# A change to a kernel

A Trainium2 kernel in Tile for eight cores. Each change is traced through the code before it is run; then its result is given, and at the end why.

## The inputs

From the reference program:

~~~python
kernel_name = 'mk_conv_attn_hybrid_d2_conv_nchw512_r4_58bc52'
~~~

The reference program's inputs, by name, type and shape, before any split over the cores:

~~~text
x: bfloat16 [16, 128, 32, 32]
L0_conv_W1: bfloat16 [8, 8, 16]
L0_conv_W2: bfloat16 [8, 16, 8]
L0_conv_M1: bfloat16 [8, 8]
L0_conv_M2: bfloat16 [8, 8]
L1_attn_W_qkv: bfloat16 [128, 512]
L1_attn_W_out: bfloat16 [256, 128]
L1_attn_b_out: bfloat16 [128]
L1_ffn_w1: bfloat16 [8, 128, 256]
L1_ffn_b1: bfloat16 [8, 256]
L1_ffn_w2: bfloat16 [8, 256, 128]
L1_ffn_b2: bfloat16 [8, 128]
L1_ffn_wg: bfloat16 [128, 8]
L1_ffn_bg: bfloat16 [8]
~~~

## The kernel

This version passes the check below. Lines that stand in the diff are not repeated here, as marked.

~~~python
import math
from collections import deque
import numpy as np
import ml_dtypes
from concourse import bass, mybir
from concourse.kernels.custom_comms.mesh import tile_mesh_allgather_device
BF = mybir.dt.bfloat16
F32 = mybir.dt.float32
A = mybir.AluOpType
F = mybir.ActivationFunctionType
X = mybir.AxisListType.X
bf16 = ml_dtypes.bfloat16
def input_shard_spec():
    return {"x": (("core_a", "core_b", "hbm"), None, None, None)}
def _dct():
    NS = 8
    mx = [0, 0, 1, -1, 0, 3, 0, 2]
    my = [0, 1, 0, -1, 3, 0, 2, 0]
    def basis(L, freq):
        pos = np.arange(L)
        r = np.cos(np.pi * freq * (pos + 0.5) / L) / np.sqrt(L)
        return r * np.sqrt(2.0) if freq != 0 else r
    w = np.zeros((128, 32, 32), np.float32)
    for i, (u, v) in enumerate(zip(mx, my)):
        w[i * 16:(i + 1) * 16] = np.outer(basis(32, u), basis(32, v)).astype(np.float32)
    return w.reshape(128, 1024)
def _consts():
    w = _dct()
# ... lines 29 to 124 stand in the diff
    tp = [sb([128, 8, 128], name=f"t{b}") for b in range(2)]
# ... lines 126 to 174 stand in the diff
        V.tensor_copy(out=wqk[:, 2:4, :, 0:16], in_=wqkv[:, 128:256].rearrange("c (g h d) -> c g h d", g=2, h=4))
        V.tensor_copy(out=wvt[:, 0:128], in_=wqkv[:, 256:384])
        pt = gen(BF)
        T.transpose(pt[:, 0:128], wqkv[:, 384:512], ident)
        wtT = sb([128, 128], name="wtT")
        V.tensor_copy(out=wtT[:], in_=pt[:, 0:128])
        pt2 = gen()
# ... lines 182 to 206 stand in the diff
        return PW.tile(shape, dt, name=name, bufs=bufs)
    def gate(b):
        xb = xt[b]
# ... lines 210 to 215 stand in the diff
        junk = small([128, 1024], BF, name="gjunk", bufs=1)
# ... lines 217 to 249 stand in the diff
        V.scalar_tensor_tensor(out=sg[:, 6:7], in0=sg[:, 4:5], scalar=va[:, 2:3], in1=sg[:, 5:6], op0=A.mult, op1=A.mult)
        ab = small([128, 2], name="gab")
        V.tensor_scalar(out=ab[:, 0:1], in0=sg[:, 6:7], scalar1=1.0, scalar2=None, op0=A.add)
        V.scalar_tensor_tensor(out=ab[:, 1:2], in0=sg[:, 6:7], scalar=-1.0, in1=gm[:, 0:1], op0=A.mult, op1=A.mult)
# ... lines 254 to 273 stand in the diff
            T.matmul(ps2[:, j:j + 1], sq[:, j * 128:(j + 1) * 128], ones1[:], start=True, stop=True)
        lg = None
        if route:
            for j in range(nb):
# ... lines 278 to 323 stand in the diff
                T.transpose(pt[:, o:o + 128], accs[g][:, j * 128:(j + 1) * 128], ident)
        pv = pt[:].rearrange("p (g j h z) -> p g j h z", g=2, j=4, h=4)
        rc = small([128, 2, 4, 4], name="rc")
        V.reciprocal(out=rc[:, :, 0:nb, :], in_=pv[:, :, 0:nb, :, 16])
        o1 = PW.tile([128, 4, 2, 4, 16], BF, name="o1")
# ... lines 329 to 341 stand in the diff
        for j in js:
            lo, hi = max(ib0, j - 1, 0), min(ib1, j + 2, 8)
            bd, org = (band["first"], 0) if j == 0 else (band["last"], 6) if j == 7 else (band["mid"], j - 1)
# ... lines 345 to 355 stand in the diff
            V.max(out=m8[:, j, :], in_=lg[:, j, :])
        dl = small([128, 4, 8], name="dl")
# ... lines 358 to 364 stand in the diff
        V.reduce_sum(out=sm[:, 0, 0:nb], in_=mk[:, 0:nb], axis=X)
        V.reciprocal(out=sm[:, 1, 0:nb], in_=sm[:, 0, 0:nb])
        cp = cpad[idx % 2]
# ... lines 368 to 414 stand in the diff
        yield from experts(b, i0, n, idx, res)
    def send(b, i0, n, yo, idx):
        every = PW.tile([128, 8, 512], BF, name="every")
        with tc.collective(replica_groups=[list(range(8))], shared_outs=[every[:]], sems=1) as cc:
            (recv,) = cc.sems
            inc = cc.remote_dma_broadcast_einops(every[:, :, 0:n], yo[:, 0:n], remote_sem=recv, repeat="R p f -> S p R f")
            cc.wait_inc(recv, inc, acquire=[every[:]])
# ... lines 422 to 471 stand in the diff
        for i in range(max(len(u["kbs"]) for u, _ in batch)):
            for u, r in batch:
                if i < len(u["kbs"]):
                    b, g, n, i0, kb = u["b"], u["g"], u["n"], u["i0"], u["kbs"][i]
                    T.matmul(u["sc"][r][:, i * n:(i + 1) * n], kp[b][g][r * 32:r * 32 + 32, kb * 128:(kb + 1) * 128],
                             qp[b][g][r * 32:r * 32 + 32, i0:i0 + n], start=True, stop=True, tile_position=(r * 32, 0))
    def ex(u, r):
        if "pt" not in u:
            u["pt"] = PP.tile([128, 4, 512], BF, name="pt")
        S.activation(out=u["pt"][:, r, :], in_=u["sc"][r][:], func=F.Exp)
    accs_of = {}
    cur = {}
    def pv(u):
        b, g, n = u["b"], u["g"], u["n"]
        if u["first"]:
            cur["acc"] = PA.tile([128, 512], F32, name="acc")
        acc = cur["acc"]
        for i, kb in enumerate(u["kbs"]):
            for r in range(4):
                T.matmul(acc[r * 32:(r + 1) * 32, 0:n], vst[b][:, kb, g * 4 + r, :], u["pt"][:, r, i * n:(i + 1) * n],
                         start=(kb == 0), stop=(kb == 7), tile_position=(0, r * 32))
# ... lines 493 to 516 stand in the diff
        j = 0
        while npv < len(units):
            t = (3 * j - 2) * EXP
# ... lines 520 to 540 stand in the diff
~~~

## The check

Each version is built for the chip and then run in the instruction-level simulator with its race detector on. The run must end, and the outputs must be finite and agree with the reference within bounds. A version can fail by a data race, a semaphore race, a deadlock, NaN or inf, wrong values, a read of memory that it has not written, or a refusal by the build. The simulator fills memory that was never written with NaN and refuses most reads of bytes that still belong to an earlier tile. Tile gives a tile its slot at its first write; tiles of one tag take their slots in the order in which the code first writes them, while other ready work may be reordered; a deadlock over slots is found when the kernel is built.

## Change 1, to the kernel above

~~~diff
--- before.py
+++ after.py
@@ -29,96 +29,95 @@
     i = np.arange(1024)
     a = np.exp(-np.abs(i[:, None] - i[None, :]) / math.e)
     an = a / a.sum(-1)[:, None]
-    first = an[0:128, 0:256]
-    mid = an[128:256, 0:384]
-    last = an[896:1024, 768:1024]
-    cent = np.eye(128) - 1.0 / 128
-    ident = np.eye(128)
-    cb = np.concatenate([cent, ident, first, mid, last], 1).astype(bf16)
-    cf = np.zeros((128, 448), np.float32)
     p = np.arange(128)
+    m1 = p[:, None] // 16 == np.arange(64)[None, :] // 8
+    m2 = np.zeros((128, 128))
+    m2[0:64] = np.arange(64)[:, None] // 8 == p[None, :] // 16
+    sel = p[:, None] == p[None, :] // 16
+    cb = np.concatenate([m1, m2, np.eye(128) - 1.0 / 128, np.eye(128), sel], 1).astype(bf16)
+    bands = np.concatenate([an[0:128, 0:256], an[128:256, 0:384], an[896:1024, 768:1024]], 1).astype(bf16)
+    cf = np.zeros((128, 132), np.float32)
     cf[:, 0:128] = (p[:, None] // 4 == p[None, :] // 4) * 0.25
     cf[:, 128] = w.sum(-1)
     cf[:, 129] = (p % 32 == 16)
-    cf[0:8, 130:258] = (p[None, :] // 16 == np.arange(8)[:, None]) * 1.0
-    cf[0:64, 258:386] = (p[None, :] // 16 == np.arange(64)[:, None] // 8) * 1.0
-    cf[:, 386:394] = 1.0 / 128
-    return w.astype(bf16), cb, cf
+    return w.astype(bf16), cb, bands, cf
 def kernel(tc, ins, outs):
     nc = tc.nc
     out = outs[0]
-    dct_np, cb_np, cf_np = _consts()
+    dct_np, cb_np, bands_np, cf_np = _consts()
     dct_d = nc.inline_tensor(dct_np, name="kc_dct")
     cb_d = nc.inline_tensor(cb_np, name="kc_cb")
+    bands_d = nc.inline_tensor(bands_np, name="kc_bands")
     cf_d = nc.inline_tensor(cf_np, name="kc_cf")
     from contextlib import ExitStack
     es = ExitStack()
     P1 = es.enter_context(tc.sbuf_pool(name="p1", bufs=1))
     PW = es.enter_context(tc.sbuf_pool(name="pw", bufs=2))
-    PP = es.enter_context(tc.sbuf_pool(name="pp", bufs=4))
+    PP = es.enter_context(tc.sbuf_pool(name="pp", bufs=6))
     PS = es.enter_context(tc.psum_pool(name="psc", bufs=5))
     PA = es.enter_context(tc.psum_pool(name="pacc", bufs=1))
     PG = [es.enter_context(tc.psum_pool(name=f"pg{i}", bufs=1)) for i in range(2)]
-    state = {"tail": False, "now": 0.0}
+    state = {"tail": True, "now": 0.0, "dve": 0.0, "mine": [], "pe": 0}
     bank_free = [0.0, 0.0]
     def sb(shape, dt=BF, name=None):
         return P1.tile(shape, dt, name=name)
-    def gen(dt=F32, hold=1300.0):
+    def gen(dt=F32, hold=False):
         shape = [128, 512 if dt == F32 else 1024]
         if state["tail"]:
             return PS.tile(shape, dt, name="sct" if dt == F32 else "sctb", tag="sc")
         i = 0 if bank_free[0] <= bank_free[1] else 1
-        bank_free[i] = state["now"] + hold
+        bank_free[i] = 1e9
+        if not hold:
+            state["mine"].append(i)
         state["last"] = i
         return PG[i].tile(shape, dt, name=f"gen{i}" if dt == F32 else f"genb{i}", tag=f"gen{i}")
     V, S, G, T = nc.vector, nc.scalar, nc.gpsimd, nc.tensor
-    xt = []
-    for b in range(2):
-        t = sb([128, 1024], name=f"x{b}")
-        xt.append(t)
-    xin = ins["x"]
-    nc.sync.dma_start(out=xt[0][:], in_=xin[0].rearrange("c h w -> c (h w)"))
+    xt = [sb([128, 1024], name=f"x{b}") for b in range(2)]
+    xin = ins["x"].rearrange("b c h w -> b c (h w)")
     dctw = sb([128, 1024], name="dctw")
-    nc.scalar.dma_start(out=dctw[:], in_=dct_d[:, :])
-    cf = sb([128, 448], F32, name="cf")
-    nc.sync.dma_start(out=cf[:], in_=cf_d[:, :])
+    cf = sb([128, 132], F32, name="cf")
+    cb = sb([128, 576], name="cb")
     w1n = sb([64, 16], name="w1n")
-    nc.sync.dma_start(out=w1n[:], in_=ins["L0_conv_W1"].rearrange("g o c -> (g o) c"))
     w2n = sb([128, 8], name="w2n")
-    nc.sync.dma_start(out=w2n[:], in_=ins["L0_conv_W2"].rearrange("g c o -> (g c) o"))
     m1t = sb([8, 8], name="m1t")
-    m2n = sb([8, 8], name="m2n")
-    with nc.allow_non_contiguous_dma(reason="8x8 transposed weight"):
-        nc.sync.dma_start(out=m1t[:], in_=ins["L0_conv_M1"].rearrange("o g -> g o"))
-    nc.sync.dma_start(out=m2n[:], in_=ins["L0_conv_M2"][:, :])
-    cb = sb([128, 1152], name="cb")
-    nc.scalar.dma_start(out=cb[:], in_=cb_d[:, :])
-    cent, ident = cb[:, 0:128], cb[:, 128:256]
-    band = {"first": cb[:, 256:512], "mid": cb[:, 512:896], "last": cb[:, 896:1152]}
+    m2t = sb([8, 8], name="m2t")
     wqkv = sb([128, 512], name="wqkv")
-    nc.scalar.dma_start(out=wqkv[:], in_=ins["L1_attn_W_qkv"][:, :])
     wo = sb([128, 2, 128], name="wo")
-    wsrc = ins["L1_attn_W_out"].rearrange("(h t d) o -> t h d o", h=8, t=2)
-    for t_ in range(2):
-        for h in range(8):
-            nc.gpsimd.dma_start(out=wo[h * 16:(h + 1) * 16, t_, :], in_=wsrc[t_, h])
-    nc.sync.dma_start(out=xt[1][:], in_=xin[1].rearrange("c h w -> c (h w)"))
+    bands = sb([128, 896], name="bands")
     bo = sb([128, 1], name="bo")
-    nc.sync.dma_start(out=bo[:], in_=ins["L1_attn_b_out"][:].rearrange("(c u) -> c u", u=1))
     w1 = sb([128, 8, 256], name="w1")
-    nc.sync.dma_start(out=w1[:], in_=ins["L1_ffn_w1"].rearrange("e d f -> d e f"))
     w2 = sb([128, 8, 2, 128], name="w2")
-    nc.sync.dma_start(out=w2[:], in_=ins["L1_ffn_w2"].rearrange("e (t f) d -> f e t d", t=2))
     b1 = sb([128, 8, 2], name="b1")
     b2t = sb([128, 8], name="b2t")
     wgn = sb([128, 8], name="wgn")
-    nc.sync.dma_start(out=wgn[:], in_=ins["L1_ffn_wg"][:, :])
     bgb = sb([128, 8], name="bgb")
-    nc.sync.dma_start(out=bgb[:], in_=ins["L1_ffn_bg"][:].partition_broadcast(128))
-    with nc.allow_non_contiguous_dma(reason="small transposed biases"):
+    with nc.allow_non_contiguous_dma(reason="small transposed weights"):
+        nc.sync.dma_start(out=xt[0][:, 0:512], in_=xin[0][:, 0:512])
+        nc.scalar.dma_start(out=xt[0][:, 512:1024], in_=xin[0][:, 512:1024])
+        nc.sync.dma_start(out=dctw[:], in_=dct_d[:, :])
+        nc.scalar.dma_start(out=cf[:], in_=cf_d[:, :])
+        S.preload_act_table_set("natural_log_exp_and_others")
+        nc.sync.dma_start(out=cb[:], in_=cb_d[:, :])
+        nc.scalar.dma_start(out=w2n[:], in_=ins["L0_conv_W2"].rearrange("g c o -> (g c) o"))
+        nc.sync.dma_start(out=w1n[:], in_=ins["L0_conv_W1"].rearrange("g o c -> (g o) c"))
+        nc.scalar.dma_start(out=m2t[:], in_=ins["L0_conv_M2"].rearrange("o g -> g o"))
+        nc.scalar.dma_start(out=m1t[:], in_=ins["L0_conv_M1"].rearrange("o g -> g o"))
+        nc.sync.dma_start(out=wqkv[:], in_=ins["L1_attn_W_qkv"][:, :])
+        wsrc = ins["L1_attn_W_out"].rearrange("(h t d) o -> t h d o", h=8, t=2)
+        for t_ in range(2):
+            nc.sync.dma_start(out=wo[:, t_, :], in_=wsrc[t_])
+        nc.sync.dma_start(out=xt[1][:], in_=xin[1])
+        nc.sync.dma_start(out=bands[:], in_=bands_d[:, :])
+        nc.sync.dma_start(out=bo[:], in_=ins["L1_attn_b_out"][:].rearrange("(c u) -> c u", u=1))
+        nc.sync.dma_start(out=w1[:], in_=ins["L1_ffn_w1"].rearrange("e d f -> d e f"))
+        nc.sync.dma_start(out=w2[:], in_=ins["L1_ffn_w2"].rearrange("e (t f) d -> f e t d", t=2))
+        nc.sync.dma_start(out=wgn[:], in_=ins["L1_ffn_wg"][:, :])
+        nc.sync.dma_start(out=bgb[:], in_=ins["L1_ffn_bg"][:].partition_broadcast(128))
         nc.sync.dma_start(out=b1[:], in_=ins["L1_ffn_b1"].rearrange("e (t f) -> f e t", t=2))
         nc.sync.dma_start(out=b2t[:], in_=ins["L1_ffn_b2"].rearrange("e d -> d e"))
-    S.preload_act_table_set("natural_log_exp_and_others")
+    mask1, mask2, cent, ident = cb[:, 0:64], cb[0:64, 64:192], cb[:, 192:320], cb[:, 320:448]
+    sel = cb[0:8, 448:576]
+    band = {"first": bands[:, 0:256], "mid": bands[:, 256:640], "last": bands[:, 640:896]}
     qp = [[sb([128, 1024], name=f"q{b}{g}") for g in range(2)] for b in range(2)]
     kp = [[sb([128, 1024], name=f"k{b}{g}") for g in range(2)] for b in range(2)]
     vst = [sb([128, 8, 8, 32], name=f"v{b}") for b in range(2)]
@@ -126,49 +125,33 @@
     wqk = sb([128, 4, 4, 32], name="wqk")
     wvt = sb([128, 256], name="wvt")
     cpad = [sb([128, 2, 4, 4, 32], name=f"cpad{i}") for i in range(2)]
+    epsg = sb([128, 1], F32, name="epsg")
+    V.memset(epsg[:], 1e-5)
+    ones1 = sb([128, 1], name="ones1")
+    V.memset(ones1[:], 1.0 / 128)
     G.memset(wqk[:], 0.0)
-    for b in range(2):
-        G.memset(vst[b][:, :, :, 16:32], 1.0)
+    G.memset(vst[0][:, :, :, 16:32], 1.0)
+    gw = sb([128, 72], name="gw")
+    gw1, gm1 = gw[:, 0:64], gw[:, 64:72]
+    gw2 = sb([64, 128], name="gw2")
+    gm2 = sb([8, 128], name="gm2")
+    e1 = sb([64, 128], name="e1")
+    e2 = sb([128, 64], name="e2")
+    G.tensor_tensor(out=e1[:].rearrange("p (g c) -> p g c", g=8), in0=w1n[:].unsqueeze(1).to_broadcast([64, 8, 16]),
+                    in1=mask2.rearrange("p (g c) -> p g c", g=8), op=A.mult)
+    G.tensor_tensor(out=e2[:].rearrange("p (g o) -> p g o", g=8), in0=w2n[:].unsqueeze(1).to_broadcast([128, 8, 8]),
+                    in1=mask1.rearrange("p (g o) -> p g o", g=8), op=A.mult)
+    psw = gen()
+    T.matmul(psw[:, 0:64], e1[:], ident[0:64, 0:64], start=True, stop=True)
+    T.matmul(psw[:, 64:72], sel, m1t[:], start=True, stop=True)
+    T.matmul(psw[0:64, 128:256], e2[:], ident, start=True, stop=True)
+    S.copy(out=gw[:], in_=psw[:, 0:72])
+    S.copy(out=gw2[:], in_=psw[0:64, 128:256])
+    G.tensor_scalar(out=gm2[:].rearrange("p (g c) -> p g c", g=8), in0=m2t[:].unsqueeze(2).to_broadcast([8, 8, 16]),
+                    scalar1=1.0 / 16, scalar2=None, op0=A.mult)
+    G.memset(vst[1][:, :, :, 16:32], 1.0)
     for i in range(2):
         G.memset(cpad[i][:], 0.0)
-    epsg = sb([128, 1], F32, name="epsg")
-    V.memset(epsg[:], 1e-5)
-    zero = sb([128, 1], F32, name="zero")
-    V.memset(zero[:], 0.0)
-    ones1 = sb([128, 1], name="ones1")
-    V.memset(ones1[:], 1.0 / 128)
-    e1 = sb([64, 128], F32, name="e1")
-    V.tensor_tensor(out=e1[:].rearrange("p (g c) -> p g c", g=8),
-                    in0=w1n[:].unsqueeze(1).to_broadcast([64, 8, 16]),
-                    in1=cf[0:64, 258:386].rearrange("p (g c) -> p g c", g=8), op=A.mult)
-    identf = sb([128, 128], F32, name="identf")
-    V.tensor_copy(out=identf[:], in_=ident)
-    psw = gen()
-    T.transpose(psw[:, 0:64], e1[:], identf[0:64, 0:64])
-    gw1 = sb([128, 64], F32, name="gw1")
-    V.tensor_copy(out=gw1[:], in_=psw[:, 0:64])
-    psw2 = gen()
-    T.transpose(psw2[:, 0:64], cf[0:64, 258:386], identf[0:64, 0:64])
-    e2 = sb([128, 64], F32, name="e2")
-    V.tensor_tensor(out=e2[:].rearrange("p (g o) -> p g o", g=8),
-                    in0=w2n[:].unsqueeze(1).to_broadcast([128, 8, 8]),
-                    in1=psw2[:, 0:64].rearrange("p (g o) -> p g o", g=8), op=A.mult)
-    psw3 = gen()
-    T.transpose(psw3[0:64, 0:128], e2[:], identf[:])
-    gw2 = sb([64, 128], F32, name="gw2")
-    V.tensor_copy(out=gw2[:], in_=psw3[0:64, 0:128])
-    m1f = sb([8, 8], F32, name="m1f")
-    m2f = sb([8, 8], F32, name="m2f")
-    V.tensor_scalar(out=m1f[:], in0=m1t[:], scalar1=1.0 / 16, scalar2=None, op0=A.mult)
-    V.tensor_copy(out=m2f[:], in_=m2n[:])
-    psw4 = gen()
-    sel = cf[0:8, 130:258]
-    T.matmul(psw4[:, 0:8], sel, m1f[:], start=True, stop=True)
-    T.matmul(psw4[0:8, 128:256], m2f[:], sel, start=True, stop=True)
-    gm1 = sb([128, 8], F32, name="gm1")
-    gm2 = sb([8, 128], F32, name="gm2")
-    V.tensor_copy(out=gm1[:], in_=psw4[:, 0:8])
-    V.tensor_copy(out=gm2[:], in_=psw4[0:8, 128:256])
     def attn_weights():
         V.tensor_scalar(out=wqk[:, 0:2, :, 0:16], in0=wqkv[:, 0:128].rearrange("c (g h d) -> c g h d", g=2, h=4),
                         scalar1=0.25, scalar2=None, op0=A.mult)
@@ -182,25 +165,33 @@
         T.matmul(pt2[:, 0:128], wtT[:], wo[:, 1, :], start=True, stop=True)
         V.tensor_copy(out=wvt[:, 128:256], in_=pt2[:, 0:128])
     nb1 = sb([128, 8, 2], F32, name="nb1")
-    bpad = sb([128, 2, 128], name="bpad")
+    pb1 = sb([128, 8, 2], F32, name="pb1")
+    bpad = sb([128, 2, 2, 128], name="bpad")
     bof = sb([128, 1], F32, name="bof")
+    bt = sb([128, 2, 2, 4, 32], name="bt")
+    G.memset(bt[:], 0.0)
+    def on_act(e, t_):
+        return t_ == 1 and e % 4 != 3
     def ffn_weights():
         V.tensor_scalar(out=nb1[:], in0=b1[:], scalar1=-1.0, scalar2=None, op0=A.mult)
+        V.tensor_copy(out=pb1[:], in_=b1[:])
         V.tensor_copy(out=bof[:], in_=bo[:])
         pb = gen()
-        for e in range(8):
-            for t_ in range(2):
-                T.matmul(pb[:, e:e + 1], w2[:, e, t_, :], b1[:, e, t_:t_ + 1], start=(t_ == 0), stop=(t_ == 1))
-        bt = sb([128, 2, 4, 32], name="bt")
-        G.memset(bt[:], 0.0)
-        V.tensor_tensor(out=bt[:, :, :, 0:1], in0=pb[:, 0:8].rearrange("p (s e u) -> p s e u", s=2, u=1),
-                        in1=b2t[:].rearrange("p (s e u) -> p s e u", s=2, u=1), op=A.add)
-        yield 900, 200
+        for i in range(2):
+            for e in range(8):
+                ts = [t_ for t_ in range(2) if i == 0 or not on_act(e, t_)]
+                for t_ in ts:
+                    T.matmul(pb[:, i * 8 + e:i * 8 + e + 1], w2[:, e, t_, :], b1[:, e, t_:t_ + 1],
+                             start=(t_ == ts[0]), stop=(t_ == ts[-1]))
+        for i in range(2):
+            V.tensor_tensor(out=bt[:, i, :, :, 0:1], in0=pb[:, i * 8:i * 8 + 8].rearrange("p (s e u) -> p s e u", s=2, u=1),
+                            in1=b2t[:].rearrange("p (s e u) -> p s e u", s=2, u=1), op=A.add)
+        yield 500, 0, 300
         pb2 = gen(BF)
-        for s_ in range(2):
-            T.transpose(pb2[:, s_ * 128:(s_ + 1) * 128], bt[:, s_].rearrange("p e z -> p (e z)"), ident)
-        V.tensor_copy(out=bpad[:].rearrange("p s d -> p (s d)"), in_=pb2[:, 0:256])
-        yield 900, 200
+        for i in range(4):
+            T.transpose(pb2[:, i * 128:(i + 1) * 128], bt[:, i // 2, i % 2].rearrange("p e z -> p (e z)"), ident)
+        V.tensor_copy(out=bpad[:].rearrange("p i s d -> p (i s d)"), in_=pb2[:, 0:512])
+        yield 600, 0, 300
     x1 = [sb([128, 1024], name=f"x1{b}") for b in range(2)]
     nt = [sb([128, 1024], name=f"n{b}") for b in range(2)]
     def small(shape, dt=F32, name=None, bufs=2):
@@ -210,6 +201,7 @@
         st = small([128, 2, 6], name="gst")
         for i in range(2):
             V.bn_stats(out=st[:, i, :], in_=xb[:, i * 512:(i + 1) * 512])
+            yield 600, 0, 0
         mv = small([128, 4], name="gmv")
         V.bn_aggr(out=mv[:, 0:2], in_=st[:])
         V.scalar_tensor_tensor(out=mv[:, 1:2], in0=mv[:, 0:1], scalar=mv[:, 0:1], in1=mv[:, 1:2], op0=A.mult, op1=A.add)
@@ -217,33 +209,36 @@
         fr = small([128, 1], name="gfr")
         V.tensor_tensor_reduce(out=junk[:], in0=xb[:], in1=dctw[:], scale=1.0, scalar=0.0,
                                op0=A.mult, op1=A.add, accum_out=fr[:])
+        yield 1400, 0, 250
         ps = gen()
         T.matmul(ps[:, 0:2], cf[:, 0:128], mv[:, 0:2], start=True, stop=True)
         gm = small([128, 2], name="ggm")
         V.tensor_copy(out=gm[:], in_=ps[:, 0:2])
-        yield 1200, 100
         va = small([128, 4], name="gva")
         V.scalar_tensor_tensor(out=va[:, 0:1], in0=gm[:, 0:1], scalar=gm[:, 0:1], in1=gm[:, 1:2], op0=A.mult, op1=A.subtract)
         V.tensor_scalar(out=va[:, 0:1], in0=va[:, 0:1], scalar1=-1.0, scalar2=0.0, op0=A.mult, op1=A.max)
-        S.activation(out=va[:, 1:2], in_=va[:, 0:1], func=F.Ln, bias=epsg[:], scale=1.0)
-        S.activation(out=va[:, 2:3], in_=va[:, 1:2], func=F.Exp, scale=-0.5)
         fq = small([128, 4], name="gfq")
         V.tensor_tensor(out=fq[:, 0:1], in0=gm[:, 0:1], in1=cf[:, 128:129], op=A.mult)
         V.tensor_tensor(out=fq[:, 1:2], in0=fr[:], in1=fq[:, 0:1], op=A.subtract)
-        V.tensor_tensor(out=fq[:, 2:3], in0=fq[:, 1:2], in1=va[:, 2:3], op=A.mult)
-        yield 1200, 100
-        ps = gen()
-        T.matmul(ps[0:64, 0:1], gw1[:], fq[:, 2:3], start=True, stop=True)
-        T.matmul(ps[0:8, 1:2], gm1[:], fq[:, 2:3], start=True, stop=True)
-        hg = small([64, 2], name="ghg")
+        yield 500, 0, 0
+        S.activation(out=va[:, 1:2], in_=va[:, 0:1], func=F.Ln, bias=epsg[:], scale=1.0)
+        S.activation(out=va[:, 2:3], in_=va[:, 1:2], func=F.Exp, scale=-0.5)
+        fb = small([128, 1], BF, name="gfb")
+        V.tensor_tensor(out=fb[:], in0=fq[:, 1:2], in1=va[:, 2:3], op=A.mult)
+        yield 100, 900, 100
+        ps = gen()
+        T.matmul(ps[0:64, 0:1], gw1, fb[:], start=True, stop=True)
+        T.matmul(ps[0:8, 1:2], gm1, fb[:], start=True, stop=True)
+        hg = small([64, 2], BF, name="ghg")
         V.tensor_scalar(out=hg[0:64, 0:1], in0=ps[0:64, 0:1], scalar1=0.0, scalar2=None, op0=A.max)
         V.tensor_scalar(out=hg[0:8, 1:2], in0=ps[0:8, 1:2], scalar1=0.0, scalar2=None, op0=A.max)
-        yield 1200, 100
+        yield 150, 100, 100
         ps = gen()
         T.matmul(ps[:, 0:1], gw2[:], hg[0:64, 0:1], start=True, stop=True)
         T.matmul(ps[:, 1:2], gm2[:], hg[0:8, 1:2], start=True, stop=True)
         sg = small([128, 8], name="gsg")
         V.tensor_scalar(out=sg[:, 0:2], in0=ps[:, 0:2], scalar1=-85.0, scalar2=None, op0=A.max)
+        yield 80, 0, 0
         S.activation(out=sg[:, 2:4], in_=sg[:, 0:2], func=F.Exp, scale=-1.0)
         V.tensor_scalar(out=sg[:, 2:4], in0=sg[:, 2:4], scalar1=1.0, scalar2=None, op0=A.add)
         V.reciprocal(out=sg[:, 4:6], in_=sg[:, 2:4])
@@ -254,20 +249,26 @@
         for c in range(2):
             V.tensor_scalar(out=x1[b][:, c * 512:(c + 1) * 512], in0=xb[:, c * 512:(c + 1) * 512],
                             scalar1=ab[:, 0:1], scalar2=ab[:, 1:2], op0=A.mult, op1=A.add)
-        yield 1200, 100
+        yield 1200, 500, 250
     def copy(eng, out_, in_):
         if eng is S:
             S.copy(out=out_, in_=in_)
         else:
             eng.tensor_copy(out=out_, in_=in_)
-    def norm(src, dst, n, fast, route):
+    def norm(src, dst, n, sq_eng, route):
         ps = gen()
         T.matmul(ps[:, 0:n], cent, src, start=True, stop=True)
-        xc = PW.tile([128, 512], BF, name="xc", bufs=3)
+        xc = PW.tile([128, 512], BF, name="xc", bufs=5)
         V.tensor_copy(out=xc[:, 0:n], in_=ps[:, 0:n])
         sq = PW.tile([128, 512], BF, name="sq")
-        V.tensor_tensor(out=sq[:, 0:n], in0=xc[:, 0:n], in1=xc[:, 0:n], op=A.mult)
-        yield 1500, 150
+        if sq_eng is S:
+            S.activation(out=sq[:, 0:n], in_=ps[:, 0:n], func=F.Square)
+        else:
+            sq_eng.tensor_tensor(out=sq[:, 0:n], in0=xc[:, 0:n], in1=xc[:, 0:n], op=A.mult)
+        if sq_eng is G:
+            yield 80 + n, 100 + 2.1 * n, 150
+        else:
+            yield 100 + 1.6 * n, 0, 150
         nb = n // 128
         ps2 = gen()
         for j in range(nb):
@@ -278,46 +279,54 @@
                 T.matmul(ps2[:, 8 + j * 8:16 + j * 8], xc[:, j * 128:(j + 1) * 128], wgn[:], start=True, stop=True)
         rs = small([128, 8], name="rs")
         S.activation(out=rs[:, 4:4 + nb], in_=ps2[:, 0:nb], func=F.Ln, bias=epsg[:], scale=1.0)
-        S.activation(out=rs[:, 0:nb], in_=rs[:, 4:4 + nb], func=F.Exp, scale=-0.5)
         rb = PW.tile([128, 4], BF, name="rb")
-        V.tensor_copy(out=rb[:, 0:nb], in_=rs[:, 0:nb])
+        S.activation(out=rb[:, 0:nb], in_=rs[:, 4:4 + nb], func=F.Exp, scale=-0.5)
         if route:
+            S.activation(out=rs[:, 0:nb], in_=rs[:, 4:4 + nb], func=F.Exp, scale=-0.5)
             lg = small([128, 4, 8], name="lg")
             V.tensor_tensor(out=lg[:, 0:nb], in0=ps2[:, 8:8 + nb * 8].rearrange("p (j e) -> p j e", e=8),
                             in1=rs[:, 0:nb].unsqueeze(2).to_broadcast([128, nb, 8]), op=A.mult)
-        yield 1500, 250
+        yield 100, 900, 250
         ps3 = gen()
         for j in range(nb):
             T.matmul(ps3[:, j * 128:(j + 1) * 128], rb[:, j:j + 1].to_broadcast([128, 128]), ident, start=True, stop=True)
         V.tensor_tensor(out=dst, in0=xc[:, 0:n], in1=ps3[:, 0:n], op=A.mult)
-        yield 1000, 250
+        yield 80 + n, 0, 250
         return lg
-    def qkv(b, c, fast):
+    have = set()
+    def proj(b, c, j, eng):
         sl = slice(c * 512, (c + 1) * 512)
-        for j in (2, 0, 3, 1):
-            ps = gen()
-            T.matmul(ps[:], wqk[:, j].rearrange("c h d -> c (h d)"), nt[b][:, sl], start=True, stop=True)
-            if j < 2:
-                copy(S if fast else V, qp[b][j][:, sl], ps[:])
+        ps = gen()
+        T.matmul(ps[:], wqk[:, j].rearrange("c h d -> c (h d)"), nt[b][:, sl], start=True, stop=True)
+        if j < 2:
+            copy(eng, qp[b][j][:, sl], ps[:])
+        elif eng is S:
+            S.activation(out=kp[b][j - 2][:, sl], in_=ps[:], func=F.Identity, bias=cf[:, 129:130], scale=1.0)
+        else:
+            V.tensor_scalar(out=kp[b][j - 2][:, sl], in0=ps[:], scalar1=cf[:, 129:130], scalar2=None, op0=A.add)
+        have.add((b, c, j))
+    def vproj(b, c, h, eng):
+        ps = gen()
+        k0 = c * 4 + h * 2
+        for i in range(2):
+            T.matmul(ps[:, i * 256:(i + 1) * 256], nt[b][:, (k0 + i) * 128:(k0 + i + 1) * 128], wvt[:], start=True, stop=True)
+        pv = ps[:].rearrange("p (k t z) -> p k t z", k=2, t=2)
+        V.tensor_copy(out=vst[b][:, k0:k0 + 2, :, 0:16], in_=pv[:, :, 0, :].rearrange("p k (h d) -> p k h d", h=8))
+        copy(eng, tp[b][:, k0:k0 + 2, :], pv[:, :, 1, :])
+        have.add((b, c, 4 + h))
+    def nrm(b, c, sq_eng):
+        sl = slice(c * 512, (c + 1) * 512)
+        yield from norm(x1[b][:, sl], nt[b][:, sl], 512, sq_eng, False)
+    def qkv_steps(b, todo):
+        for c, j in todo:
+            if j < 4:
+                proj(b, c, j, V)
             else:
-                V.tensor_scalar(out=kp[b][j - 2][:, sl], in0=ps[:], scalar1=cf[:, 129:130], scalar2=None, op0=A.add)
-            yield 0, 250
-        for h in range(2):
-            ps = gen(hold=1900.0)
-            k0 = c * 4 + h * 2
-            for i in range(2):
-                T.matmul(ps[:, i * 256:(i + 1) * 256], nt[b][:, (k0 + i) * 128:(k0 + i + 1) * 128], wvt[:], start=True, stop=True)
-            pv = ps[:].rearrange("p (k t z) -> p k t z", k=2, t=2)
-            V.tensor_copy(out=vst[b][:, k0:k0 + 2, :, 0:16], in_=pv[:, :, 0, :].rearrange("p k (h d) -> p k h d", h=8))
-            copy(S if fast else V, tp[b][:, k0:k0 + 2, :], pv[:, :, 1, :])
-            yield 0, 250
-    def tokens(b, c, fast):
-        sl = slice(c * 512, (c + 1) * 512)
-        yield from norm(x1[b][:, sl], nt[b][:, sl], 512, fast, False)
-        yield from qkv(b, c, fast)
+                vproj(b, c, j - 4, V)
+            yield 680, (-1e4 if (c, j) != todo[-1] else 0), 250
     def post(b, i0, n, accs, idx, res):
         nb = n // 128
-        pt = gen(BF, hold=2200.0)
+        pt = gen(BF)
         for g in range(2):
             for j in range(nb):
                 o = g * 512 + j * 128
@@ -329,13 +338,13 @@
         for g in range(2):
             V.tensor_tensor(out=o1[:, 0:nb, g], in0=pv[:, g, 0:nb, :, 0:16],
                             in1=rc[:, g, 0:nb, :].unsqueeze(3).to_broadcast([128, nb, 4, 16]), op=A.mult)
-        yield 1900, 300
+        yield 300 + 1.4 * n, 0, 300
         pt = gen(BF)
         for j in range(nb):
             T.transpose(pt[:, j * 128:(j + 1) * 128], o1[:, j].rearrange("p g h d -> p (g h d)"), ident)
         o1T = PW.tile([128, 512], BF, name="o1T")
         V.tensor_copy(out=o1T[:, 0:n], in_=pt[:, 0:n])
-        yield 1100, 600
+        yield 80 + .5 * n, 0, 600
         ps = gen()
         ib0, ib1 = i0 // 128, i0 // 128 + nb
         js = [j for j in range(8) if j + 1 >= ib0 and j - 1 < ib1]
@@ -345,11 +354,11 @@
             T.matmul(ps[:, (lo - ib0) * 128:(hi - ib0) * 128], tp[b][:, j, :], bd[:, (lo - org) * 128:(hi - org) * 128],
                      start=(j == js[0]), stop=False, skip_group_check=True)
         T.matmul(ps[:, 0:n], wo[:, 0, :], o1T[:, 0:n], start=False, stop=True, skip_group_check=True)
-        x2 = PW.tile([128, 512], BF, name="x2", bufs=3)
+        x2 = PW.tile([128, 512], BF, name="x2", bufs=5)
         V.scalar_tensor_tensor(out=x2[:, 0:n], in0=ps[:, 0:n], scalar=bof[:], in1=x1[b][:, i0:i0 + n], op0=A.add, op1=A.add)
-        yield 1300, 250
-        n2 = PW.tile([128, 512], BF, name="n2", bufs=3)
-        lg = yield from norm(x2[:, 0:n], n2[:, 0:n], n, False, True)
+        yield 130 + n, 0, 250
+        n2 = PW.tile([128, 512], BF, name="n2", bufs=5)
+        lg = yield from norm(x2[:, 0:n], n2[:, 0:n], n, V if state["tail"] else G, True)
         V.tensor_tensor(out=lg[:, 0:nb], in0=lg[:, 0:nb], in1=bgb[:].unsqueeze(1).to_broadcast([128, nb, 8]), op=A.add)
         m8 = small([128, 4, 8], name="m8")
         for j in range(nb):
@@ -358,7 +367,7 @@
         V.tensor_tensor(out=dl[:, 0:nb], in0=lg[:, 0:nb], in1=m8[:, 0:nb, 0:1].to_broadcast([128, nb, 8]), op=A.subtract)
         mk = small([128, 4, 8], name="mk")
         V.tensor_tensor(out=mk[:, 0:nb], in0=lg[:, 0:nb], in1=m8[:, 0:nb, 1:2].to_broadcast([128, nb, 8]), op=A.is_ge)
-        yield 900, 0
+        yield 900, 0, 0
         S.activation(out=dl[:, 0:nb], in_=dl[:, 0:nb], func=F.Exp)
         V.tensor_tensor(out=mk[:, 0:nb], in0=mk[:, 0:nb], in1=dl[:, 0:nb], op=A.mult)
         sm = small([128, 2, 4], name="sm")
@@ -368,47 +377,58 @@
         V.tensor_tensor(out=cp[:, :, 0:nb, :, 0].rearrange("p s j e -> p j s e"),
                         in0=mk[:, 0:nb].rearrange("p j (s e) -> p j s e", s=2),
                         in1=sm[:, 1, 0:nb].unsqueeze(2).unsqueeze(3).to_broadcast([128, nb, 2, 4]), op=A.mult)
-        yield 1200, 500
-        pt = gen(BF, hold=2000.0)
+        yield 500, 500, 500
+        pt = gen(BF)
         for s_ in range(2):
             for j in range(nb):
                 T.transpose(pt[:, s_ * 512 + j * 128:s_ * 512 + (j + 1) * 128],
                             cp[:, s_, j].rearrange("p e z -> p (e z)"), ident)
-        ct = PW.tile([128, 2, 512], BF, name="ct", bufs=3)
+        ct = PW.tile([128, 2, 512], BF, name="ct", bufs=5)
         V.tensor_copy(out=ct[:, :, 0:n], in_=pt[:].rearrange("p (s t) -> p s t", s=2)[:, :, 0:n])
-        cbc = PW.tile([128, 8, 512], BF, name="cbc")
+        cbc = PW.tile([128, 8, 512], BF, name="cbc", bufs=3)
         for e in range(8):
             r = 32 * (e % 4)
             G.partition_broadcast(cbc[:, e, 0:n], ct[r:r + 1, e // 4, 0:n], channels=128)
         res.append((x2, n2, ct, cbc))
-        yield 2000, 250
+        yield 80 + n, 800, 250
     def experts(b, i0, n, idx, res):
         x2, n2, ct, cbc = res[0]
         hs = []
+        mode = state["tail"]
+        acts = set()
         for e in range(8):
             for t_ in range(2):
-                ph = gen(hold=1200.0)
+                ph = gen()
                 T.matmul(ph[:, 0:n], w1[:, e, t_ * 128:(t_ + 1) * 128], n2[:, 0:n], start=True, stop=True)
-                hh = PW.tile([128, 512], BF, name="hh", bufs=18)
+                hh = PW.tile([128, 512], BF, name="hh", bufs=32)
+                if mode and on_act(e, t_):
+                    rl = PW.tile([128, 512], BF, name="rl", bufs=3)
+                    S.activation(out=rl[:, 0:n], in_=ph[:, 0:n], func=F.Relu, bias=pb1[:, e, t_:t_ + 1], scale=1.0)
+                    G.tensor_tensor(out=hh[:, 0:n], in0=rl[:, 0:n], in1=cbc[:, e, 0:n], op=A.mult)
+                    acts.add(e)
+                    hs.append((w2[:, e, t_, :], hh))
+                    yield 0, -400, 250
+                    continue
                 V.scalar_tensor_tensor(out=hh[:, 0:n], in0=ph[:, 0:n], scalar=nb1[:, e, t_:t_ + 1], in1=cbc[:, e, 0:n],
                                        op0=A.max, op1=A.mult)
                 hs.append((w2[:, e, t_, :], hh))
-                yield 0, 250
-        yield 300, 700
-        py = gen(hold=1e9)
+                yield 130 + n, -1e4, 250
+        yield 0, 900, 700
+        py = gen(hold=True)
         bank = state.get("last")
+        tail = state["tail"]
         for s_ in range(2):
-            T.matmul(py[:, 0:n], bpad[:, s_, :], ct[:, s_, 0:n], start=(s_ == 0), stop=False)
+            T.matmul(py[:, 0:n], bpad[:, int(mode), s_, :], ct[:, s_, 0:n], start=(s_ == 0), stop=False)
         for i, (w_, hh) in enumerate(hs):
             T.matmul(py[:, 0:n], w_, hh[:, 0:n], start=False, stop=(i == 15))
             if i % 3 == 1 and i != 15:
-                yield 0, 650
+                yield 0, 0, 650, False
         yo = PW.tile([128, 512], BF, name="yo")
         V.tensor_tensor(out=yo[:, 0:n], in0=py[:, 0:n], in1=x2[:, 0:n], op=A.add)
-        if not state["tail"]:
-            bank_free[bank] = state["now"] + 1500
+        if not tail:
+            state["mine"].append(bank)
         send(b, i0, n, yo, idx)
-        yield 0, 0
+        yield 80 + n, 0, 0
     def chunk_post(b, i0, n, accs, idx):
         res = []
         yield from post(b, i0, n, accs, idx, res)
@@ -422,50 +442,63 @@
         dst = out.rearrange("(r b) c h w -> b c r (h w)", b=2)[b]
         nc.sync.dma_start(out=dst[:, :, i0:i0 + n], in_=every[:, :, 0:n])
     streams = []
-    def add(g, lat=0.0, cost=250):
-        s_ = {"g": g, "ready": state["now"] + lat, "cost": cost, "done": False}
+    def add(g, prio, cost=250, after=None):
+        s_ = {"g": g, "ready": state["now"], "cost": cost, "done": False, "prio": prio, "after": after, "bank": bool(cost)}
         streams.append(s_)
+        streams.sort(key=lambda q: q["prio"])
         return s_
     def step(s_):
+        now = state["now"]
+        pe = s_["cost"]
+        state["mine"] = []
         try:
-            lat, cost = next(s_["g"])
-            s_["ready"], s_["cost"] = state["now"] + lat, cost
+            dve, extra, cost, *bank = next(s_["g"])
         except StopIteration:
             s_["done"] = True
             streams.remove(s_)
+            return
+        f = now + pe + 200
+        if dve:
+            f = max(f, state["dve"]) + dve
+            state["dve"] = f
+        for i in state["mine"]:
+            bank_free[i] = f + 100
+        s_["ready"] = f + 100 + extra
+        s_["cost"] = cost
+        s_["bank"] = bool(cost) and not bank
     def pump(budget):
         spent = 0
-        while True:
+        while spent < budget:
             for s_ in streams:
-                if s_["ready"] > state["now"]:
+                if s_["ready"] > state["now"] or (s_["after"] and s_["after"] not in have):
                     continue
-                if s_["cost"] and state["tail"] is False and min(bank_free) > state["now"]:
+                if s_["bank"] and not state["tail"] and min(bank_free) > state["now"] + spent + 300:
+                    continue
+                if state["dve"] > state["now"] + 1600:
                     continue
                 if spent and spent + s_["cost"] > budget:
                     continue
-                spent += s_["cost"]
+                spent += max(s_["cost"], 1)
                 step(s_)
                 break
             else:
                 return
-            if spent >= budget:
-                return
-    def finish(s_):
-        while not s_["done"]:
+    def run_until(s_, keys):
+        while not s_["done"] and not all(q in have for q in keys):
             state["now"] = max(state["now"], s_["ready"])
             step(s_)
     def drain(g):
-        for lat, _ in g:
-            state["now"] += lat
+        for _ in g:
+            pass
     EXP = 478.0
     units = []
-    chunks = [(0, 0, 512), (0, 512, 512), (1, 0, 512), (1, 512, 512)]
+    chunks = [(0, 0, 512), (0, 512, 512), (1, 0, 512), (1, 512, 256), (1, 768, 256)]
     for idx, (b, i0, n) in enumerate(chunks):
         m = 512 // n
         for g in range(2):
             for kq in range(8 // m):
                 units.append({"idx": idx, "b": b, "i0": i0, "n": n, "g": g, "kbs": list(range(kq * m, (kq + 1) * m)),
-                              "first": kq == 0, "last": kq == 8 // m - 1})
+                              "first": kq == 0, "last": kq == 8 // m - 1, "k": len(units)})
     def qk(batch):
         for u, r in batch:
             u.setdefault("sc", {})[r] = PS.tile([128, 512], F32, name="sc")
@@ -493,24 +526,36 @@
         if u["last"]:
             as_ = PW.tile([128, 512], BF, name=f"accs{g}")
             V.tensor_copy(out=as_[:, 0:n], in_=acc[:, 0:n])
+            state["dve"] = max(state["dve"], state["now"] + 400) + 100 + n
             accs_of.setdefault(u["idx"], []).append(as_)
             if g == 1:
-                add(chunk_post(b, u["i0"], n, accs_of[u["idx"]], u["idx"]), 1100, 600)
+                s_ = add(chunk_post(b, u["i0"], n, accs_of[u["idx"]], u["idx"]), 10 + u["idx"], 300)
+                s_["ready"] = state["dve"] + 100
     E = mybir.EngineType
     drain(gate(0))
     attn_weights()
-    drain(tokens(0, 0, True))
+    drain(nrm(0, 0, S))
+    proj(0, 0, 2, V)
+    proj(0, 0, 0, S)
+    n01 = nrm(0, 1, G)
+    next(n01)
+    state["tail"] = False
     with tc.manual_schedule(engines={E.PE, E.Activation, E.DVE}):
-        state["now"] = 0.0
+        state["now"] = state["dve"] = 0.0
         bank_free[:] = [0.0, 0.0]
-        s01 = add(tokens(0, 1, False))
+        def image0():
+            yield from qkv_steps(0, [(0, 4), (0, 5)])
+            yield from n01
+            yield from qkv_steps(0, [(1, 2), (1, 4), (1, 5), (0, 3), (0, 1), (1, 3), (1, 0), (1, 1)])
         def image1():
             yield from gate(1)
-            yield from tokens(1, 0, False)
-            yield from tokens(1, 1, False)
-        s1 = add(image1())
-        sw = add(ffn_weights())
-        need = {4: s01, 32: s1}
+            for c in range(2):
+                yield from nrm(1, c, G)
+                yield from qkv_steps(1, [(c, 2), (c, 0), (c, 3), (c, 1), (c, 4), (c, 5)])
+        s0 = add(image0(), 0)
+        s1 = add(image1(), 1, 0, after=(0, 1, 5))
+        add(ffn_weights(), 0.5, after=(0, 0, 1))
+        streams_of = {0: s0, 1: s1}
         exps = [(u, r) for u in units for r in range(4)]
         NE = len(exps)
         done_ex = npv = 0
@@ -520,21 +565,27 @@
             state["now"] = max(state["now"], t)
             batch = exps[3 * j:3 * j + 3]
             for u, _ in batch:
-                k = units.index(u)
-                if k in need and not need[k]["done"]:
-                    finish(need[k])
+                run_until(streams_of[u["b"]], [(u["b"], u["i0"] // 512, u["g"])] + [(u["b"], kb // 4, 2 + u["g"]) for kb in u["kbs"]])
             if batch:
                 qk(batch)
             while done_ex < min(NE, 3 * j + 1):
                 ex(*exps[done_ex])
                 done_ex += 1
             state["now"] += EXP
-            if npv < len(units) and 4 * npv + 4.5 <= 3 * j - 2:
-                pv(units[npv])
+            if npv < len(units) and 4 * npv + (4.5 if npv > 3 else 9) <= 3 * j - 2:
+                u = units[npv]
+                run_until(streams_of[u["b"]], [(u["b"], kb // 4, 4 + (kb % 4) // 2) for kb in u["kbs"]])
+                if not batch and streams and 0:
+                    pump(300)
+                pv(u)
                 npv += 1
-            pump(600)
+            pump(400)
+            state["now"] += 450
+            pump(300)
             j += 1
         state["tail"] = True
         while streams:
-            finish(streams[0])
+            n0 = len(streams)
+            pump(300)
+            state["now"] += 300
     es.close()
~~~

### Trace

1. The diff, in order.
 - `_consts`: `cb` becomes 576 bf16 columns (two masks, cent, ident, sel), `bands` is a new 896-column tensor, and `cf` shrinks to 132 columns.
 - Pools and state: `PP` goes from 4 to 6 slots. `state["tail"]` starts True. `gen` marks its bank `1e9`, to be released by `step`.
 - Loads: `xt[0]` is split in two, `wo` arrives in two DMAs instead of sixteen, and `m2t` replaces `m2n`.
 - Gate weights: built in bf16 through one bank, `psw`; `e1`, `e2` and `gm2` are made on GpSimd.
 - `ffn_weights`: `bpad` and `bt` gain a variant index, and `pb1` is new.
 - `gate` and `norm`: more yields in `gate`, bf16 `fb` and `hg`, `rb` written by ScalarE, and a choice of engine for the square.
 - `proj`, `vproj`, `have`: replace whole-stream waits with keys.
 - `post`, `experts`: `xc`, `x2`, `n2`, `ct` 5 slots, `cbc` 3, `hh` 32, new `rl` 3; a ScalarE path in the tail.
 - Scheduler: `add`, `step`, `pump`, `run_until`; the last chunk is split into two of 256; the tail interleaves streams.

2. Do the new constants mean the same? `mask1` is columns 0:64, `mask2` 64:192, cent 192:320, ident 320:448, sel 448:576; the concatenation 64+128+128+128+128 gives 576. `sel` row k is 1 where `p // 16 == k`, as in the old `cf[0:8, 130:258]`. The band slices 256+384+256 make 896. `cf` columns 128 and 129 keep their places. This agrees.

3. Is `gm2` still right without its matmul? Formerly `m2f` transposed times `sel` gave M2[g(c), o] at row o. Now `m2t[o, g]` = M2[g, o] by the rearrange, and the broadcast over 16 gives the same entry times 1/16. The old factor 1/16 sat on `m1f`, before the ReLU; a positive factor passes through a ReLU. Same product.

4. `psw`: `e1` [64,128] against ident[0:64,0:64] gives [128,64]; `sel` [8,128] with `m1t` [8,8] gives columns 64:72; `e2` [128,64] gives rows 0:64, columns 128:256. Each is one matmul with start and stop, so one clearing the bank's written-bits harms none: the Trainium skill's PSUM page says bits, not data, are cleared. Both ScalarE copies read only written columns.

5. GpSimd operands: `e1`, `e2`, `gm2`, the `sq` on G and the `hh` on G read only SBUF (`rl`, `cbc`, `xc`). None touches PSUM. The square on ScalarE reads `ps` beside VectorE's copy; both are dependency-tracked tile accesses of one bank, which Tile serializes.

6. `wo[:, t_, :]` is [128,128], and `wsrc[t_]` is [8,16,128] with h stride 32 rows. Is the pairing legal? The element count is 16384 on both sides, in matching order: row h*16+d. The SBUF side keeps partitions in dim 0, so the DMA page's partition rule is not violated. Whether the builder demands equal shapes is not printed; the data order is right.

7. Space, in bytes per partition with 32-byte padding.
 - P1: inputs, constants and weights through `bgb` 19648; q and k 16384; `vst` 8192; `tp` 4096; `wqk`, `wvt`, `cpad` 5632; gate pieces and `wtT` 1376; `nb1`, `pb1`, `bpad`, `bt`, `bof` 2208; `x1`, `nt` 8192. Sum 65728.
 - PP: 6 × 4096 = 24576.
 - PW: `every` 16384, `cbc` 24576, `hh` 32768, `rl` 3072, `xc`+`x2`+`n2` 15360, `ct` 10240, `sq`, `o1`, `o1T`, `yo` 8192, `accs` 4096, `gjunk` 2048, small tiles about 2176. Sum 118912.
 - Total 209216 against about 208 KiB. About 3.7 KiB remain.

8. The bias variant. VectorE computes max(h, -b)·c, which needs b·c restored; variant 0 sums both halves. The ScalarE path computes relu(h+b)·c, which needs none; variant 1 leaves out `t_ == 1` where `e % 4 != 3`, exactly `on_act`. `mode` is captured once and selects both path and `int(mode)`. With one element in `ts`, start and stop coincide. Consistent.

9. Are keys written before use? Image 0: (0,0,2) and (0,0,0) come from `proj`; the list supplies the other ten. Image 1 loops over all six per half. Unit 0 needs (0,0,0) and (0,0,2); unit 8 needs (0,0,1) and (0,0,3); `pv` needs keys 4 and 5. Every chunk reads all eight key blocks, so every `vproj` that writes `tp` precedes `post`. `ffn_weights`, priority 0.5, opens at (0,0,1), before unit 8, while `post` starts after unit 15 at priority 10. So `bof` and `bpad` are written in time.

10. Slots of "sc" in the loop: before `ex` in trip j, 3j+3 are written and 3j-2 exponentiated, so five are open, and there are five. `pt`: `pv(0)` comes at j=4 (9 ≤ 10) with 13 exponentials done, four units open; `pv(3)` at j=8 with 25 done, units 3 to 6 open. Six slots suffice. The late trips use 4.5, with fewer open.

11. Can the gen banks deadlock? Each `gen` tile but `py` has its readers emitted in the same step, so a later occupant waits only on earlier instructions. `py` holds its bank at 1e9 while the other remains. `yield 0, 0, 650, False` makes `bank` a non-empty list, so the holder continues without a bank test. Two held banks plus a forced `run_until` would be bad, but chunk 1 starts its post sixteen units after chunk 0, and lower indices go first.

12. Tail: streams for chunks 2, 3 and 4 may interleave. Is `hh` short? Two streams hold 32. A third needs chunk 2 unfinished when chunk 4 reaches its experts. Chunk 2's attention ends sixteen units earlier, about 21 trips, and it has priority; chunk 4 must first pass roughly nine yields. `py` takes one of five "sc" slots, and slots come from a free pool, so others continue. The tail loop ends since `now` grows by 300 each turn and the bank test is off.

13. `sq` has two slots: `n01` opens one before the loop, and `image1` waits for (0,1,5), after `n01`'s norm. Its readers follow in PE order, so reuse waits on earlier matmuls. `cpad[idx % 2]` for 256-wide chunk 4 writes j 0:2 and reads j 0:2; column 0 alone changes, zeros stay.

14. Weighing: values, keys and slots agree on paper. The riskiest new access is `wo[:, t_, :]` from a three-dimensional source, closed by equal element order and count; next is the interleaved `hh` use, closed by 32 slots and stream priority. The forecast is that the check passes, with residual risk in the build (the shape pairing, the 3.7 KiB margin) and in slot order.

Verdict before the run: it passes the check (chance of passing: 70 in 100).

### Result

The version passed the check.

## Why change 1 passed

A near version deadlocked:

~~~text
concourse.bass_interp.DeadlockException: Deadlock detected!
Tile x2_2265 (needed by I-2266, InstTensorScalarPtr from kernel.py::347) is waiting for a slot of tag 'x2' (without tag= or offset=, a tile's tag is its name) of pool 'pw' (bufs=3); all of that tag's slots are held by x2_1667, x2_1748, x2_2187.
Tile sct_2307 (needed by I-2308, InstMatmult from kernel.py::391) is waiting for a slot of tag 'sc' of pool 'psc' (bufs=5); all of that tag's slots are held by sct_2199, sct_2260, sct_2273, sct_2283, sct_2303.
If the tiles on a line above must be live at the same time, raise bufs= for their tag or give some of them another tag.
[cut]
~~~

From that version to this one (the hunks that bear on the fault; 12 others are left out):

~~~diff
--- before.py
+++ after.py
@@ -248,5 +259,5 @@
         ps = gen()
         T.matmul(ps[:, 0:n], cent, src, start=True, stop=True)
-        xc = PW.tile([128, 512], BF, name="xc", bufs=3)
+        xc = PW.tile([128, 512], BF, name="xc", bufs=5)
         V.tensor_copy(out=xc[:, 0:n], in_=ps[:, 0:n])
         sq = PW.tile([128, 512], BF, name="sq")
@@ -344,9 +355,9 @@
                      start=(j == js[0]), stop=False, skip_group_check=True)
         T.matmul(ps[:, 0:n], wo[:, 0, :], o1T[:, 0:n], start=False, stop=True, skip_group_check=True)
-        x2 = PW.tile([128, 512], BF, name="x2", bufs=3)
+        x2 = PW.tile([128, 512], BF, name="x2", bufs=5)
         V.scalar_tensor_tensor(out=x2[:, 0:n], in0=ps[:, 0:n], scalar=bof[:], in1=x1[b][:, i0:i0 + n], op0=A.add, op1=A.add)
         yield 130 + n, 0, 250
-        n2 = PW.tile([128, 512], BF, name="n2", bufs=3)
-        lg = yield from norm(x2[:, 0:n], n2[:, 0:n], n, V, True)
+        n2 = PW.tile([128, 512], BF, name="n2", bufs=5)
+        lg = yield from norm(x2[:, 0:n], n2[:, 0:n], n, V if state["tail"] else G, True)
         V.tensor_tensor(out=lg[:, 0:nb], in0=lg[:, 0:nb], in1=bgb[:].unsqueeze(1).to_broadcast([128, nb, 8]), op=A.add)
         m8 = small([128, 4, 8], name="m8")
@@ -373,5 +384,5 @@
                 T.transpose(pt[:, s_ * 512 + j * 128:s_ * 512 + (j + 1) * 128],
                             cp[:, s_, j].rearrange("p e z -> p (e z)"), ident)
-        ct = PW.tile([128, 2, 512], BF, name="ct", bufs=3)
+        ct = PW.tile([128, 2, 512], BF, name="ct", bufs=5)
         V.tensor_copy(out=ct[:, :, 0:n], in_=pt[:].rearrange("p (s t) -> p s t", s=2)[:, :, 0:n])
         cbc = PW.tile([128, 8, 512], BF, name="cbc", bufs=3)
@@ -568,5 +580,7 @@
                 pv(u)
                 npv += 1
-            pump(600)
+            pump(400)
+            state["now"] += 450
+            pump(300)
             j += 1
         state["tail"] = True
~~~

The place most likely to break is the slot of tag `x2`. A chunk writes `x2` in `post` and frees it only after the add that reads it into `yo`, at the end of `experts`. The tail loop `pump(300)` and the attention loop interleave several chunk streams, and DVE stands under `tc.manual_schedule`, where its order is taken as the code writes it. Another chunk's `x2` write can therefore stand ahead of the add that would free a slot.

The near version ran with `x2` at `bufs=3`. Its message says `x2_2265` waits while `x2_1667`, `x2_1748` and `x2_2187` hold all three slots, so four chunks had overlapping lifetimes. The second line, five `sct` tiles held, is likely a consequence: a stalled DVE evacuates nothing.

Here `x2`, `n2`, `ct` and `xc` have `bufs=5`, and `chunks` has five entries. Each of the first three is allocated once per chunk, so none can run out whatever the interleaving. The message names only `x2` and `sc`; `n2` and `ct` live nearly as long. The pump pacing (`pump(400)`, then `pump(300)`) and the engine of the square in `norm` also differ, and 12 hunks are not shown, so five slots alone were not run. The rule comes from the message and the code: tiles live together need that many `bufs`.

On a chip. No chip run of this version is shown, and a pass in the simulator leaves that open.

The trace in hindsight. The pass was forecast, but no step closed the real risk. Step 7 counted "`xc`+`x2`+`n2` 15360" as space only, and no step compared `x2`, `n2` or `ct` slots with five chunks in flight.

Step 14 misranks: "The riskiest new access is `wo[:, t_, :]`". The near run shows the riskiest was `x2`, closed by `bufs=5`. Step 12 asked the right kind of question, but of `hh`, and closed it on stream priority, which is a guess about pacing. Its remark that "slots come from a free pool, so others continue" does not hold once DVE is stalled: the near run's second line shows all five `sc` slots held. Step 13 counted the two `sq` slots for `n01` and `image1` only; the `norm` of each chunk's `post` writes `sq` too, and those streams were not counted.

Recounted, step 7's 209216 bytes, step 10's five open scores and four open units, and step 12's 21 trips hold. The pass settles the `wo` shapes, the space margin and the `hh` order for this build.

To carry over. When a change lets several chunk generators interleave on manually scheduled engines, count for each tag how many tiles the chunks together can hold between first write and last read, and compare that with `bufs`.
